# A change to a kernel

A Trainium2 kernel in raw Bass. Each change is traced through the code before it is run; then its result is given, and at the end why.

## The inputs

From the reference program:

~~~python
kernel_name = 'mk_xattn_seq_d4_seqx_r8_47f2be'
~~~

The reference program's inputs, by name, type and shape:

~~~text
x: float32 [4, 256, 128]
ctx_512: float32 [4, 256, 64]
mask_BxSxS_ik0: int32 [4, 256, 256]
mask_Bx1xS2_if1: int32 [4, 1, 256]
L0_xattn_norm_g: float32 [128]
L0_xattn_norm_b: float32 [128]
L0_xattn_sa_kv: float32 [6, 128, 2048]
L0_xattn_sa_q: float32 [6, 128, 1024]
L0_xattn_sa_ow: float32 [6, 1024, 128]
L0_xattn_sa_ob: float32 [6, 128]
L0_xattn_ca_kv: float32 [6, 64, 2048]
L0_xattn_ca_q: float32 [6, 128, 1024]
L0_xattn_ca_ow: float32 [6, 1024, 128]
L0_xattn_ca_ob: float32 [6, 128]
L0_xattn_ff_w1: float32 [6, 128, 512]
L0_xattn_ff_b1: float32 [6, 512]
L0_xattn_ff_w2: float32 [6, 512, 128]
L0_xattn_ff_b2: float32 [6, 128]
L0_xattn_pre_g: float32 [6, 128]
L0_xattn_pre_b: float32 [6, 128]
L1_xattn_Wq: float32 [128, 128]
L1_xattn_bq: float32 [128]
L1_xattn_Wk: float32 [64, 128]
L1_xattn_bk: float32 [128]
L1_xattn_Wv: float32 [64, 128]
L1_xattn_bv: float32 [128]
L1_xattn_Wo: float32 [128, 128]
L1_xattn_bo: float32 [128]
L2_xattn_Wq: float32 [128, 128]
L2_xattn_bq: float32 [128]
L2_xattn_Wk: float32 [64, 128]
L2_xattn_bk: float32 [128]
L2_xattn_Wv: float32 [64, 128]
L2_xattn_bv: float32 [128]
L2_xattn_gamma: float32 [128]
L2_xattn_beta: float32 [128]
L3_xattn_Wq: float32 [128, 128]
L3_xattn_bq: float32 [128]
L3_xattn_Wk: float32 [64, 128]
L3_xattn_bk: float32 [128]
L3_xattn_Wv: float32 [64, 128]
L3_xattn_bv: float32 [128]
L3_xattn_Wo: float32 [128, 128]
L3_xattn_bo: float32 [128]
~~~

## The kernel

This version passes the check below. Parts that the changes do not touch are left out, as marked.

~~~python
from contextlib import ExitStack
import concourse.bass as bass
from concourse import mybir
F32 = mybir.dt.float32
F32R = mybir.dt.float32r
I32 = mybir.dt.int32
ALU = mybir.AluOpType
ACT = mybir.ActivationFunctionType
B, S, TD, SD = 4, 256, 128, 64
LAYERS, H, D, FF = 6, 16, 64, 512
P = 128
RT = S // P
PAIRS = H // 2
SELF = B * PAIRS
STEPS = 2 * SELF
LEAD = 3
CUT = PAIRS
MASKED = -float(2 ** 100)
EPS, EPS2 = 1e-5, 1e-6
# ... lines 20 to 28 stand in the diff
        for c in range(2 * RT):
            start = (STEPS if next_layers("v", b, c) else 0) + PAIRS * b + PAIRS // 2 * (c // RT)
# ... lines 31 to 34 left out
        end = SELF + PAIRS * (b + 1) + 1
        out.append(("norm_mlp", b, 0, end + 2, end + 2))
        out += [("mlp_up", b, c, end + 3 + c, end + 3 + c) for c in range(2)]
# ... lines 38 to 44 stand in the diff
    for s in steps:
        can = [f for f in left if f[3] <= s]
        if can:
# ... lines 48 to 50 left out
            plan[s] = f[:3]
    assert not left, left
# ... lines 53 to 62 stand in the diff
LAST.update(zip([s for s in LAST_RANGE if s > SELF + 1 and s not in LAST],
                [("context", b, net) for net in range(3) for b in range(B)]))
assert len([f for f in LAST.values() if f[0] == "context"]) == 3 * B
OUTS = {PAIRS * (b + 1) + 1 + (SELF if kind == "cross_out" else 0): (kind, b, 0)
# ... lines 67 to 72 stand in the diff
        self.layer, self.steps, self.plan = layer, steps, plan
        self.order = [plan[s] for s in sorted(plan)]
        self.fillers_before, self.norms_before, self.adds_before = fillers_before, norms_before, adds_before
        self.turns_before, self.folds_before = turns_before, folds_before
        self.residual_at = {} if plan is WARM else {
            **OUTS, **{s: f for s, f in plan.items() if f[0] in RESIDUAL}}
        self.residual = [self.residual_at[s] for s in sorted(self.residual_at)]
        self.normed = [f for f in self.residual if plan is not LAST or f[0] != "mlp_down"]
        self.turns = [f for f in self.order if f[0].startswith("norm")]
# ... lines 82 to 87 stand in the diff
        return self.adds_before + self.residual.index(f)
    def norm_of(self, f):
        return self.norms_before + self.normed.index(f)
    def outs(self, f):
        return self.layer * len(OUTS) + [OUTS[s] for s in sorted(OUTS)].index(f)
    def turn(self, f):
        return self.turns_before + self.turns.index(f)
    def fold(self, f):
        return self.folds_before + self.folds.index(f)
    def rows_ready(self, f):
        if self.plan is WARM:
            return f[1] + 1
        if f[0] == "norm_self" and f[1] >= 2:
            return self.norms_before
        source = {"norm_cross": "self_out", "norm_mlp": "cross_out", "norm_self": "mlp_down"}[f[0]]
        return self.norm_of((source, f[1], 0)) + 1
    def count(self, used, s, before, order):
        here = [order.index(f) for step, f in self.plan.items() if f in used and step < s]
        return before + max((i + 1 for i in here), default=0)
    def taken(self, used, s):
        return self.count(used, s, self.fillers_before, self.order)
    def turned(self, used, s):
        return self.count(used, s, self.turns_before, self.turns)
# ... lines 111 to 131 left out
    return order.index((net, b)) + 1
def behind(s):
# ... lines 134 to 150 stand in the diff
def wait_apart(engine, semaphore, n, passed):
    engine.wait_ge(semaphore, n)
    engine.sem_inc(passed, 1)
def decoder_kernel(nc, t, out):
    ctx = ExitStack()
    with ctx:
        def sb(name, shape, dt=F32):
            return ctx.enter_context(nc.sbuf_tensor(name, shape, dt))
        def sem(name):
            return ctx.enter_context(nc.semaphore(name))
        x = sb("x", [P, B, RT, TD])
        z = sb("z", [P, B, RT, TD])
# ... lines 163 to 170 stand in the diff
        attT = sb("attT", [P, 2, S])
        neg_self = sb("neg_self", [P, B, RT, S])
        neg_cross = sb("neg_cross", [P, B, S])
        neg_none = sb("neg_none", [P, S])
        ident = sb("ident", [P, P])
        srcT = sb("srcT", [P, B, S])
# ... lines 177 to 189 stand in the diff
        c_hi = sb("c_hi", [P, PAIRS, 2 * SD], F32R)
        c_lo = sb("c_lo", [P, PAIRS, 2 * SD], F32R)
        fold_o = sb("fold_o", [P, PAIRS, TD])
# ... lines 193 to 218 left out
        e_sum = sb("e_sum", [P, B, RT])
        e_inv = sb("e_inv", [P, B, RT])
# ... lines 221 to 231 stand in the diff
        out_ps = ctx.enter_context(nc.psum_tensor("out_ps", [P, 512], F32))
        q_ps = ctx.enter_context(nc.psum_tensor("q_ps", [P, 2, S], F32))
# ... lines 234 to 279 stand in the diff
            q.dma_start(rows[:, 0, :], row.partition_broadcast(P)).then_inc(attw_loaded, 16)
            q.dma_start(cw_qT, t["ca_qT"][l].rearrange(pairs, r=P)).then_inc(attw_loaded, 16)
            q.dma_start(cw_o, t["ca_ow"][l].rearrange(pairs, r=P)).then_inc(attw_loaded, 16)
            blocks(q, cw_kT, t["ca_kvT"][l], 0, SD, attw_loaded)
# ... lines 284 to 294 left out
        block = ctx.enter_context(nc.Block())
        @block.sync
# ... lines 297 to 303 stand in the diff
                         t["mask_self"].rearrange("b (r p) k -> p b r k", p=P)).then_inc(masks_loaded, 16)
            sp.dma_start(neg_cross[:, :, :].bitcast(I32).rearrange("p b k -> p (b k)"),
                         t["mask_cross"].rearrange("b a k -> a (b k)").partition_broadcast(P)).then_inc(masks_loaded, 16)
            for j in range(2):
                sp.dma_start(srcT[j * SD:(j + 1) * SD, :, :], t["srcT"][:, :, :]).then_inc(ctx_loaded, 16)
            sp.dma_start(src[:, :, :, :], t["ctx"].rearrange("b (r p) d -> p b r d", p=P)).then_inc(ctx_loaded, 16)
            sp.wait_ge(cw_zeroed, 2)
            load_attw(sp, 0)
            load_mlp(sp, 0)
            for n, name in enumerate(("L1", "L2", "L3")):
                sp.dma_start(e_wq[:, n, :], t[name + "_Wq"]).then_inc(e_loaded, 16)
                sp.dma_start(e_wk[:, n, :], t[name + "_Wk"]).then_inc(e_loaded, 16)
                sp.dma_start(e_wv[:, n, :], t[name + "_Wv"]).then_inc(e_loaded, 16)
                for i, bias in enumerate(("_bq", "_bk", "_bv")):
                    sp.dma_start(e_bqkv[:, n, i:i + 1], col(name + bias)).then_inc(e_loaded, 16)
            sp.dma_start(e_wo[:, 0, :], t["L1_Wo"]).then_inc(e_loaded, 16)
            sp.dma_start(e_wo[:, 1, :], t["L3_Wo"]).then_inc(e_loaded, 16)
# ... lines 321 to 323 left out
            with sp.Fori(0, LAYERS - 1) as l:
# ... lines 325 to 327 left out
                wait_apart(sp, scores_ready, 2 * seg.pair(41), waits_passed)
                wait_apart(sp, bias_added, seg.adds_before + B, waits_passed)
                load_attw(sp, l + 1)
                wait_apart(sp, scores_ready, 2 * seg.pair(73), waits_passed)
                wait_apart(sp, bias_added, seg.adds_before + NORMS, waits_passed)
                load_mlp(sp, l + 1)
            for b in range(B):
                sp.wait_ge(E["x"], nth("x", 2, b))
                sp.dma_start(out[b].rearrange("(r p) d -> p r d", p=P), x[:, b]).then_inc(stored, 16)
            sp.wait_ge(stored, 16 * B)
        E_DMAS = 3 * 6 + 2 + 5
        @block.tensor
        def _(pe):
            def head_scores(seg, s, j):
                layer_s = s % STEPS
# ... lines 343 to 356 stand in the diff
                cross, b, c = layer_s >= SELF, layer_s % SELF // PAIRS, layer_s % PAIRS
                wait(pe, q_taken, seg.pair(s))
# ... lines 359 to 379 stand in the diff
                                                 probs[:, 2 * (s % 2) + j, r, k * P:(k + 1) * P], ident[:, :])
                mm.then_inc(turned_ready, 1)
# ... lines 382 to 394 stand in the diff
                mm.then_inc(att_ready, 1)
            def output(seg, s):
                layer_s = s % STEPS
                cross, c = layer_s >= SELF, layer_s % PAIRS
                pe.wait_ge(att_taken, seg.pair(s) + 1)
                if c == 0:
                    wait(pe, out_taken, seg.layer * len(OUTS) + s // PAIRS)
                    if not cross:
                        pe.wait_ge(attw_loaded, 16 * ATTW_DMAS * (seg.layer + s // STEPS + 1))
                w = fold_o if cross else w_o
                for r in range(RT):
                    mm = nc.tensor.matmul(out_ps[:, r * P:(r + 1) * P], attT[:, s % 2, r * P:(r + 1) * P], w[:, c, :],
                                          start=(c == 0 and r == 0), stop=(c == PAIRS - 1 and r == RT - 1))
                if c == PAIRS - 1:
                    mm.then_inc(out_ready, 1)
            def filler(seg, f, weights, bank=None):
                kind, b, c = f
                if bank is None:
                    bank = proj[:, :]
                    wait(pe, proj_taken, seg.filler(f))
                if kind in ("norm_self", "norm_cross", "norm_mlp"):
                    pe.wait_ge(z_ready, weights)
                    for r in range(RT):
                        mm = nc.tensor.transpose(bank[:, r * P:(r + 1) * P], z[:, b, r, :], ident[:, :])
                elif kind == "v":
                    half, r = c // RT, c % RT
                    if weights is not None:
                        pe.wait_ge(v_split, weights[0])
                        pe.wait_ge(tn_ready, weights[1])
# ... lines 424 to 434 stand in the diff
                        mm = nc.tensor.matmul(bank[:, i * P:(i + 1) * P], cw_qT[:, 4 * c + i, :],
                                              cw_kT[:, 4 * c + i, :], start=True, stop=True)
                elif kind == "fold_o":
                    pe.wait_ge(attw_loaded, weights)
                    for i in range(4):
                        mm = nc.tensor.matmul(bank[:, i * P:(i + 1) * P], cw_vT[:, 4 * c + i, :],
                                              cw_o[:, 4 * c + i, :], start=True, stop=True)
                elif kind == "context":
                    if weights:
                        pe.wait_ge(e_loaded, weights)
                    nc.tensor.matmul(bank[:, 0:S], e_wk[:, c, :], srcT[0:SD, b, :], start=True, stop=True)
                    for r in range(RT):
                        mm = nc.tensor.matmul(bank[:, S + r * P:S + (r + 1) * P], srcT[0:SD, b, r * P:(r + 1) * P],
                                              e_wv[:, c, :], start=True, stop=True)
                elif kind == "mlp_up":
                    pe.wait_ge(up_split, weights[0])
                    pe.wait_ge(tn_ready, weights[1])
                    for j in range(2):
                        cols = slice((2 * c + j) * P, (2 * c + j + 1) * P)
                        for i, (w, tn) in enumerate(((up_hi, tn_hi), (up_hi, tn_lo), (up_lo, tn_hi))):
                            mm = nc.tensor.matmul(bank[:, j * S:(j + 1) * S], w[:, cols], tn[:, b, :],
                                                  start=(i == 0), stop=(i == 2))
                elif kind == "mlp_down":
                    for r in range(RT):
                        for i in range(FF // P):
                            mm = nc.tensor.matmul(bank[:, r * P:(r + 1) * P], upT[:, i, r * P:(r + 1) * P],
                                                  w_down[:, i, :], start=(i == 0), stop=(i == FF // P - 1))
                mm.then_inc(proj_ready, 1)
            def weights_of(seg, s, f):
                kind, b, c = f
                if kind.startswith("norm"):
# ... lines 466 to 473 stand in the diff
                    return 16 * ATTW_DMAS * (seg.layer + 1)
                if kind == "mlp_up":
                    return seg.layer + 1, seg.turned([("norm_mlp", b, 0)], s)
                return None
            def stage(net, name, b):
                if name == "rows":
                    if net:
                        pe.wait_ge(E["x"], nth("x", net - 1, b))
                    else:
                        pe.wait_ge(proj_taken, last_segment().filler(("mlp_down", b, 0)) + 1)
                    for r in range(RT):
                        mm = nc.tensor.transpose(e_a[b][:, 0, r * P:(r + 1) * P], x[:, b, r, :], ident[:, :])
                    mm.then_inc(E["rows_ps"], 1)
# ... lines 487 to 490 left out
                elif name == "scores":
                    pe.wait_ge(E["query"], nth("query", net, b))
                    for r in range(RT):
                        at = slice(r * P, (r + 1) * P)
                        lhs, rhs = (e_kT[:, B + b, at], e_qT[:, b, :]) if net == 1 else (
                            e_qT[:, b, at], e_kT[:, net * B + b, :])
                        mm = nc.tensor.matmul(e_b[b][:, r, :], lhs, rhs, start=True, stop=True)
                    mm.then_inc(E["scores_ps"], 1)
                elif name == "turn" and net != 1:
                    pe.wait_ge(E["norm"], nth("norm", net, b))
                    for k in range(RT):
                        for r in range(RT):
                            mm = nc.tensor.transpose(e_a[b][:, k, r * P:(r + 1) * P],
                                                     e_probs[:, b * RT + r, k * P:(k + 1) * P], ident[:, :])
                    mm.then_inc(E["turned_ps"], 1)
                elif name == "values":
                    pe.wait_ge(E["turned"], nth("turned", net, b))
                    for k in range(RT):
                        mm = nc.tensor.matmul(e_b[b][:, 0, :], e_v[:, (net * B + b) * RT + k, :],
                                              e_probsT[:, b * RT + k, :], start=(k == 0), stop=(k == RT - 1))
                    mm.then_inc(E["values_ps"], 1)
                elif name == "out" and net == 1:
                    pe.wait_ge(E["norm"], nth("norm", net, b))
                    for r in range(RT):
                        for k in range(RT):
                            mm = nc.tensor.matmul(e_a[b][:, 0, r * P:(r + 1) * P],
# ... lines 517 to 519 left out
                elif name == "out":
                    pe.wait_ge(E["values"], nth("values", net, b))
                    for r in range(RT):
                        mm = nc.tensor.matmul(e_a[b][:, 0, r * P:(r + 1) * P], e_aT[:, b, r * P:(r + 1) * P],
                                              e_wo[:, net // 2, :], start=True, stop=True)
                    mm.then_inc(E["out_ps"], 1)
            def steps(seg, final=False):
                for s in seg.steps:
# ... lines 528 to 537 left out
                    if s in seg.plan:
                        filler(seg, seg.plan[s], weights_of(seg, s, seg.plan[s]))
                    if not (final and s > STEPS) and not (seg.plan is WARM and s == STEPS):
                        pair_values(seg, s - 1)
                    for e in behind(s) if final else []:
# ... lines 543 to 560 stand in the diff
            with pe.Fori(0, LAYERS - 1) as l:
                steps(body_segment(l))
            steps(last_segment(), final=True)
        @block.scalar
        def _(act):
            def exps(seg, s, j):
                act.wait_ge(shifted, seg.pair(s) * 2 + j + 1)
                slot = 2 * (s % 2) + j
                for r in range(RT):
                    e = nc.scalar.activation(probs[:, slot, r, :], scores[:, j, r, :], ACT.Exp,
# ... lines 571 to 586 stand in the diff
                act.wait_ge(proj_ready, n + 1)
                quarters = bank[:, :].rearrange("p (a b) -> p a b", a=4)
                if kind.startswith("norm"):
                    if kind == "norm_mlp":
                        act.wait_ge(mlp_loaded, 16 * MLP_DMAS * (layer + 1))
                    gb = pre_gb if kind == "norm_mlp" else norm_gb
                    for dst in (tnT[:, :], tn_hi[:, b, :]):
                        a = nc.scalar.activation(dst, bank[:, 0:S], ACT.Identity, scale=gb[:, 0:1], bias=gb[:, 1:2])
                    a.then_inc(proj_taken, 1)
                elif kind == "mlp_up":
                    for i in range(2):
# ... lines 598 to 606 stand in the diff
                    nc.scalar.activation(e_kT[:, c * B + b, :], bank[:, 0:S], ACT.Identity, bias=e_bqkv[:, c, 1:2])
                    nc.scalar.activation(e_v[:, (c * B + b) * RT:(c * B + b + 1) * RT, :], halves(bank[:, :])[:, 1, :],
                                         ACT.Copy).then_inc(proj_taken, 1)
                elif kind == "fold_o":
                    nc.scalar.activation(fold_o[:, 4 * c:4 * c + 4, :], quarters, ACT.Copy).then_inc(proj_taken, 1)
                elif kind == "v":
                    nc.scalar.activation(v[:, b % 2, c % RT, (c // RT) * 512:(c // RT + 1) * 512], bank[:, :],
                                         ACT.Copy).then_inc(proj_taken, 1)
            def stage(net, name, b):
                if name == "rows":
                    act.wait_ge(E["rows_ps"], nth("rows_ps", net, b))
                    nc.scalar.activation(e_xT[:, b, :], e_a[b][:, 0, :], ACT.Copy).then_inc(E["rowsT"], 1)
# ... lines 619 to 628 left out
                elif name == "turn" and net != 1:
                    act.wait_ge(E["turned_ps"], nth("turned_ps", net, b))
                    nc.scalar.activation(e_probsT[:, b * RT:(b + 1) * RT, :], e_a[b], ACT.Copy).then_inc(E["turned"], 1)
# ... lines 632 to 635 left out
            def steps(seg, final=False):
                for s in seg.steps:
                    if s > seg.steps[0] and not (final and s > STEPS + 1) and not (seg.plan is WARM and s == STEPS + 1):
                        take_att(seg, s - 2)
                    heads = not (final and s >= STEPS - 1)
                    if heads:
                        exps(seg, s + 1, 0)
                    if not (final and s >= STEPS - LEAD):
# ... lines 644 to 649 stand in the diff
                        stage(*e)
                if not final:
# ... lines 652 to 670 left out
        def _(dve):
            def shift(seg, s, j):
                layer_s = s % STEPS
                cross, b = layer_s >= SELF, layer_s % SELF // PAIRS
                slot = 2 * (s % 2) + j
                wait_apart(dve, scores_ready, seg.pair(s) * 2 + j + 1, waits_passed)
                for r in range(RT):
                    d = nc.vector.tensor_tensor_reduce(
                        out=scores[:, j, r, :], in0=scores[:, j, r, :],
                        in1=neg_cross[:, b, :] if cross else neg_self[:, b, r, :], scale=-SCALE, scalar=3e38,
                        op0=ALU.add, op1=ALU.min, accum_out=min_u[:, slot, r:r + 1])
                d.then_inc(shifted, 1)
            def invert(seg, s, j):
# ... lines 684 to 711 stand in the diff
                d = nc.vector.tensor_tensor(lo, whole, hi.bitcast(F32), ALU.subtract)
                if ready is not None:
                    d.then_inc(ready, 1)
            def split_v(part, layer):
# ... lines 716 to 722 stand in the diff
                at = slice(part * 256, (part + 1) * 256)
                split(w_up[:, at], up_hi[:, at], up_lo[:, at], up_hi_ready, up_split if part == 1 else None,
                      2 * layer + part)
            def stats(b, n):
# ... lines 727 to 729 left out
                wait_apart(dve, bn_ready, n + 1, waits_passed)
# ... lines 731 to 735 left out
            def add(seg, f):
                if f[0] == "mlp_down":
                    ready, taken, n, bank = proj_ready, proj_taken, seg.filler(f), proj
                else:
                    ready, taken, n, bank = out_ready, out_taken, seg.outs(f), out_ps
# ... lines 741 to 746 left out
            def stage(net, name, b):
                if name == "rows" and net == 1:
                    dve.wait_ge(proj_taken, last_segment().filler(("context", b, net)) + 1)
                    for r in range(RT):
                        at = (B + b) * RT + r
# ... lines 752 to 794 left out
            def steps(seg, final=False):
                for s in seg.steps:
                    heads = not (final and s >= STEPS - 1)
                    turns = not (final and s >= STEPS)
                    f = seg.plan.get(s, ("",))
# ... lines 800 to 811 stand in the diff
                        invert(seg, s + 1, 1)
                    if f[0] in SPLIT:
# ... lines 814 to 819 stand in the diff
                        split_up(s - SPLIT_UP, seg.layer)
                    if s in seg.residual_at:
                        add(seg, seg.residual_at[s])
# ... lines 823 to 834 stand in the diff
            for m in (neg_self[:, :, :, :].rearrange("p a b c -> p (a b c)"), neg_cross[:, :, :].rearrange("p a b -> p (a b)")):
                nc.vector.tensor_scalar(m, m.bitcast(I32), 0, MASKED, ALU.is_equal, ALU.mult).then_inc(neg_ready, 1)
            dve.wait_ge(neg_ready, 3)
            for j in range(2):
                shift(seg, STEPS, j)
# ... lines 840 to 845 stand in the diff
            dve.wait_ge(ctx_loaded, 16 * 3)
            split(srcT[:, :, :], src_hi[:, :, :], src_lo[:, :, :], src_hi_ready, src_split, 0)
# ... lines 848 to 853 left out
        def _(pool):
            def scale_probs(seg, s, j):
                slot = 2 * (s % 2) + j
                wait_apart(pool, inv_ready, seg.pair(s) * 2 + j + 1, waits_passed)
                for r in range(RT):
# ... lines 859 to 864 stand in the diff
                wait_apart(pool, rstd_ready, n + 1, waits_passed)
                for r in range(RT):
                    g = nc.gpsimd.tensor_scalar(z[:, b, r, :], x[:, b, r, :], mean_var[:, b, r, 0:1],
                                                rstd[:, b, r:r + 1], ALU.subtract, ALU.mult)
                g.then_inc(z_ready, 1)
            def split_tn(n_filler, b):
                pool.wait_ge(proj_taken, n_filler + 1)
                nc.gpsimd.tensor_tensor(tn_lo[:, b, :], tnT[:, :], tn_hi[:, b, :].bitcast(F32), ALU.subtract
                                        ).then_inc(tn_ready, 1)
            def add_bias(seg, f):
                kind, b, _ = f
                i = RESIDUAL.index(kind)
                if i == 0:
                    pool.wait_ge(attw_loaded, 16 * ATTW_DMAS * (seg.layer + 1))
# ... lines 879 to 900 left out
            def steps(seg, final=False):
                for s in seg.steps:
                    f = seg.residual_at.get(s)
                    if f:
# ... lines 905 to 910 stand in the diff
                    if f in seg.normed:
                        normalise(f[1], seg.norm_of(f))
                    if seg.plan is WARM and s in WARM_NORMS:
# ... lines 914 to 920 left out
            for w in (cw_kT, cw_vT):
                nc.gpsimd.memset(w, 0.0).then_inc(cw_zeroed, 1)
            nc.gpsimd.memset(neg_none[:, :], 0.0).then_inc(neg_ready, 1)
            pool.wait_ge(half_ready, 1)
# ... lines 925 to 932 stand in the diff
                steps(body_segment(l))
            pool.wait_ge(e_loaded, 16 * E_DMAS)
            steps(last_segment(), final=True)
def kernel(**inputs):
    import numpy as np
    import concourse.bacc as bacc
    from concourse.bass_utils import run_bass_kernel_spmd
# ... lines 940 to 947 stand in the diff
    for net, names in (("L1", ("Wq", "bq", "Wk", "bk", "Wv", "bv", "Wo", "bo")),
# ... lines 949 to 962 left out
~~~

## The check

Each version is built for the chip and then run in the instruction-level simulator with its race detector on. The run must end, and the outputs must be finite and agree with the reference within bounds. A version can fail by a data race, a semaphore race, a deadlock, NaN or inf, wrong values, a read of memory that it has not written, or a refusal by the build. The simulator fills memory that was never written with NaN and refuses most reads of bytes that still belong to an earlier tile. The race detector takes semaphore waits and drains, with what follows from them, as order. Queue order serves between TensorE's matmuls and transposes, except in the row-tile case below; on another engine it does not order a compute instruction's write after an earlier compute instruction's read, whatever the distance. It also counts as data races, when nothing orders them, two engines on one PSUM bank and 32-partition quadrant, reads included; two matmuls from different row tiles of one tiling mode into one bank and quadrant; and two Pool instructions in which different Q7 cores both read or both write the same 16 partitions, the cores being counted from each operand's start partition. A wait on an engine's compute instruction covers its earlier compute instructions. Most reads of SBUF or PSUM bytes last written under another tensor's name are refused, padding included.

## Change 1, to the kernel above

~~~diff
--- before.py
+++ after.py
@@ -20,9 +20,9 @@
 SCALE = D ** -0.5
 SCALE1 = TD ** -0.5
 RESIDUAL = ("self_out", "cross_out", "mlp_down")
-SPLIT = ("fold_a", "fold_q")
+SPLIT = ("fold_q",)
 def next_layers(kind, b, c):
-    return kind == "fold_a" or kind == "norm_self" and b < 2 or kind == "v" and (b == 0 or b == 1 and c < RT)
+    return kind == "norm_self" and b < 2 or kind == "v" and (b == 0 or b == 1 and c < RT)
 def body_fillers():
     out = []
     for b in range(B):
@@ -38,7 +38,6 @@
         out.append(("mlp_down", b, 0, end + 5, end + 5))
         out.append(("norm_self", b, 0) + ((end + 7, end + 7) if b < 2 else (CUT + 1, PAIRS * b - LEAD - 2)))
     out += [("fold_q", 0, c, 10, 27) for c in range(2)] + [("fold_o", 0, c, 30, 33) for c in range(2)]
-    out += [("fold_a", 0, c, 34, 59) for c in range(PAIRS // 2)]
     return out
 def place(fillers, steps):
     plan, left = {}, list(fillers)
@@ -53,10 +52,10 @@
     return plan
 STEP_RANGE = range(CUT, CUT + STEPS)
 PLAN = place(body_fillers(), STEP_RANGE)
-START = [("fold_a", 0, 0), ("fold_a", 0, 1), ("fold_a", 0, 2), ("norm_self", 0, 0), ("v", 0, 0), ("v", 0, 1)]
+START = [("norm_self", 0, 0), ("v", 0, 0), ("v", 0, 1)]
 WARM_RANGE = range(STEPS, STEPS + CUT)
 WARM = {STEPS + i: f for i, f in enumerate(
-    [("fold_a", 0, 3), ("norm_self", 1, 0), ("v", 0, 2), ("v", 0, 3), ("v", 1, 0), ("v", 1, 1)])}
+    [("norm_self", 1, 0), ("v", 0, 2), ("v", 0, 3), ("v", 1, 0), ("v", 1, 1)])}
 WARM_NORMS = {STEPS + 2: 2, STEPS + 4: 3}
 LAST = {s: f for s, f in PLAN.items() if not next_layers(*f)}
 LAST_RANGE = range(CUT, max(LAST) + 1)
@@ -67,6 +66,7 @@
         for kind in ("self_out", "cross_out") for b in range(B)}
 NORMS = 3 * B
 SPLIT_V = 27
+SPLIT_QK = {34 + 3 * i: i for i in range(PAIRS)}
 SPLIT_UP = 22
 class Segment:
     def __init__(self, layer, steps, plan, fillers_before, norms_before, adds_before, turns_before, folds_before):
@@ -82,6 +82,8 @@
         self.folds = [f for f in self.order if f[0] in SPLIT]
     def pair(self, s):
         return self.layer * STEPS + s
+    def self_pair(self, s):
+        return (self.layer + s // STEPS) * SELF + s % STEPS
     def filler(self, f):
         return self.fillers_before + self.order.index(f)
     def adds(self, f):
@@ -134,17 +136,17 @@
     t = (s - ROUNDS_FROM) * ROUNDS_A_STEP
     rounds = [] if t < 0 else ROUNDS[t:] if s == LAST_RANGE[-1] else ROUNDS[t:t + ROUNDS_A_STEP]
     return [e for r in rounds for e in r]
-N_BODY, TURNS_BODY, FOLDS_BODY = len(PLAN), NORMS, PAIRS // 2 + 2
+N_BODY, TURNS_BODY, FOLDS_BODY = len(PLAN), NORMS, 2
 N_WARM = len(START) + len(WARM)
 def warm_segment():
-    return Segment(-1, WARM_RANGE, WARM, len(START), B, 0, 1, len([f for f in START if f[0] in SPLIT]))
+    return Segment(-1, WARM_RANGE, WARM, len(START), B, 0, 1, 0)
 def body_segment(layer):
     return Segment(layer, STEP_RANGE, PLAN, layer * N_BODY + N_WARM, layer * NORMS + B, layer * NORMS,
-                   layer * TURNS_BODY + 2, layer * FOLDS_BODY + PAIRS // 2)
+                   layer * TURNS_BODY + 2, layer * FOLDS_BODY)
 def last_segment():
     n = LAYERS - 1
     return Segment(n, LAST_RANGE, LAST, n * N_BODY + N_WARM, n * NORMS + B, n * NORMS, n * TURNS_BODY + 2,
-                   n * FOLDS_BODY + PAIRS // 2)
+                   n * FOLDS_BODY)
 def wait(engine, semaphore, n):
     if not isinstance(n, int) or n > 0:
         engine.wait_ge(semaphore, n)
@@ -163,8 +165,8 @@
         tnT = sb("tnT", [P, S])
         tn_hi = sb("tn_hi", [P, B, S], F32R)
         tn_lo = sb("tn_lo", [P, B, S], F32R)
-        q_hi = sb("q_hi", [P, 4, 2, S], F32R)
-        q_lo = sb("q_lo", [P, 4, 2, S], F32R)
+        qk = sb("qk", [P, 4, 2, 2, S], F32R)
+        k_lo = sb("k_lo", [P, 4, 2, S], F32R)
         v = sb("v", [P, 2, RT, H * D])
         probs = sb("probs", [P, 4, RT, S])
         probsT = sb("probsT", [P, 4, RT, S])
@@ -177,13 +179,11 @@
         src_hi = sb("src_hi", [P, B, S], F32R)
         src_lo = sb("src_lo", [P, B, S], F32R)
         src = sb("src", [P, B, RT, SD])
-        w_qT = sb("w_qT", [P, PAIRS, TD])
-        w_kT = sb("w_kT", [P, PAIRS, 2 * TD])
-        w_v = sb("w_v", [P, H * D])
+        w_qkv = sb("w_qkv", [P, 3, H * D])
+        qk_hi = sb("qk_hi", [P, 2, H * D], F32R)
+        qk_lo = sb("qk_lo", [P, 2, H * D], F32R)
         v_hi = sb("v_hi", [P, H * D], F32R)
         v_lo = sb("v_lo", [P, H * D], F32R)
-        a_hi = sb("a_hi", [P, PAIRS, 2 * TD], F32R)
-        a_lo = sb("a_lo", [P, PAIRS, 2 * TD], F32R)
         w_o = sb("w_o", [P, PAIRS, TD])
         cw = sb("cw", [P, 4, PAIRS, TD])
         cw_qT, cw_kT, cw_vT, cw_o = (cw[:, i] for i in range(4))
@@ -221,11 +221,12 @@
         part = lambda a, lo, n, m: a[:, lo:lo + n * m].rearrange("p (n m) -> p n m", m=m)
         cw_flat = cw[:, :, :, :].rearrange("p a b c -> p (a b c)")
         e_v = part(v[:, :, :, :].rearrange("p a b c -> p (a b c)"), 0, 3 * B * RT, TD)
-        e_probs = part(w_kT[:, :, :].rearrange("p a b -> p (a b)"), 0, B * RT, S)
+        qkv_flat = w_qkv[:, :, :].rearrange("p a b -> p (a b)")
+        e_probs = part(qkv_flat, 0, B * RT, S)
         e_probsT = part(cw_flat, 0, B * RT, S)
         e_xT = part(cw_flat, 2 * B * S, B, S)
         e_qT = part(cw_flat, 3 * B * S, B, S)
-        e_aT = part(w_qT[:, :, :].rearrange("p a b -> p (a b)"), 0, B, S)
+        e_aT = part(qkv_flat, B * RT * S, B, S)
         scores = ctx.enter_context(nc.psum_tensor("scores", [P, 2, RT, S], F32))
         turned = ctx.enter_context(nc.psum_tensor("turned", [P, 2, RT, S], F32))
         att = ctx.enter_context(nc.psum_tensor("att", [P, 512], F32))
@@ -234,46 +235,45 @@
         proj = ctx.enter_context(nc.psum_tensor("proj", [P, 512], F32))
         halves = lambda a: a.rearrange("p (a b) -> p a b", a=RT)
         flat = lambda a: a.rearrange("p a b -> p (a b)")
-        start_banks = [flat(scores[:, 0]), flat(scores[:, 1]), flat(turned[:, 0]), flat(turned[:, 1]),
-                       att[:, :], out_ps[:, :]]
+        start_banks = [flat(turned[:, 0]), att[:, :], out_ps[:, :]]
         e_a = [turned[:, 0], turned[:, 1], halves(att[:, :]), halves(out_ps[:, :])]
         e_b = [scores[:, 0], scores[:, 1], q_ps[:, :, :], halves(proj[:, :])]
         x_loaded, consts_loaded, masks_loaded = sem("x_loaded"), sem("consts_loaded"), sem("masks_loaded")
         ctx_loaded, e_loaded = sem("ctx_loaded"), sem("e_loaded")
         self_loaded, attw_loaded, mlp_loaded = sem("self_loaded"), sem("attw_loaded"), sem("mlp_loaded")
         ident_zeroed, ident_ready = sem("ident_zeroed"), sem("ident_ready")
-        w_kT_zeroed, cw_zeroed, neg_ready = sem("w_kT_zeroed"), sem("cw_zeroed"), sem("neg_ready")
+        cw_zeroed, neg_ready, k_lo_zeroed = sem("cw_zeroed"), sem("neg_ready"), sem("k_lo_zeroed")
         half_ready = sem("half_ready")
         scores_ready, turned_ready, att_ready, proj_ready = (
             sem("scores_ready"), sem("turned_ready"), sem("att_ready"), sem("proj_ready"))
         out_ready, out_taken = sem("out_ready"), sem("out_taken")
         proj_taken = sem("proj_taken")
         q_ready, q_hi_taken, q_taken = sem("q_ready"), sem("q_hi_taken"), sem("q_taken")
+        k_doubled = sem("k_doubled")
+        qk_hi_ready, qk_split = sem("qk_hi_ready"), sem("qk_split")
         fold_hi_taken = sem("fold_hi_taken")
         tn_ready = sem("tn_ready")
         v_hi_ready, v_split, up_hi_ready, up_split = sem("v_hi_ready"), sem("v_split"), sem("up_hi_ready"), sem("up_split")
         src_hi_ready, src_split = sem("src_hi_ready"), sem("src_split")
         shifted = sem("shifted")
         exp_done, inv_ready, probs_ready = sem("exp_done"), sem("inv_ready"), sem("probs_ready")
-        turned_taken, att_taken = sem("turned_taken"), sem("att_taken")
+        turned_taken = [sem("turned0_taken"), sem("turned1_taken")]
+        att_taken = sem("att_taken")
         bn_ready, mv_ready, var_ready, rstd_ready, z_ready = (
             sem("bn_ready"), sem("mv_ready"), sem("var_ready"), sem("rstd_ready"), sem("z_ready"))
         bias_added = sem("bias_added")
         waits_passed = sem("waits_passed")
         E = {n: sem("e_" + n) for n in SIGNALLED}
         stored = sem("stored")
-        SELF_DMAS, ATTW_DMAS, MLP_DMAS = 4, 8, 7
+        SELF_DMAS, ATTW_DMAS, MLP_DMAS = 2, 8, 7
         pairs = "(c r) m -> r c m"
         def blocks(q, w, kvT, first, size, loaded):
             heads = kvT[first:first + H * D].rearrange("(c h r) m -> h r c m", h=2, r=D)
             for j in range(2):
                 q.dma_start(w[j * D:(j + 1) * D, :, j * size:(j + 1) * size], heads[j]).then_inc(loaded, 16)
-        def load_self(q, l, zeroed=None):
-            q.dma_start(w_qT[:, :, :], t["sa_qT"][l].rearrange(pairs, r=P)).then_inc(self_loaded, 16)
-            if zeroed is not None:
-                q.wait_ge(zeroed, 1)
-            blocks(q, w_kT, t["sa_kT"][l], 0, TD, self_loaded)
-            q.dma_start(w_v[:, :], t["sa_kv"][l][:, H * D:2 * H * D]).then_inc(self_loaded, 16)
+        def load_self(q, l):
+            q.dma_start(w_qkv[:, 0, :], t["sa_q"][l]).then_inc(self_loaded, 16)
+            q.dma_start(w_qkv[:, 1:3, :], t["sa_kv"][l].rearrange("r (a m) -> r a m", a=2)).then_inc(self_loaded, 16)
         def load_attw(q, l):
             row = t["sa_ob"][l:l + 1, :] if isinstance(l, int) else t["sa_ob"][bass.ds(l, 1), :]
             q.dma_start(w_o[:, :, :], t["sa_ow"][l].rearrange(pairs, r=P)).then_inc(attw_loaded, 16)
@@ -297,7 +297,7 @@
         def _(sp):
             sp.dma_start(x[:, :, :, :], t["x"].rearrange("b (r p) d -> p b r d", p=P)).then_inc(x_loaded, 16)
             col = lambda n: t[n].rearrange("(r a) -> r a", a=1)
-            load_self(sp, 0, w_kT_zeroed)
+            load_self(sp, 0)
             sp.dma_start(norm_gb[:, 0:1], col("norm_g")).then_inc(consts_loaded, 16)
             sp.dma_start(norm_gb[:, 1:2], col("norm_b")).then_inc(consts_loaded, 16)
             sp.dma_start(neg_self[:, :, :, :].bitcast(I32),
@@ -343,14 +343,14 @@
                 cross, b, c = layer_s >= SELF, layer_s % SELF // PAIRS, layer_s % PAIRS
                 if j == 0:
                     pe.wait_ge(q_taken, seg.pair(s) + 1)
+                    if not cross:
+                        pe.wait_ge(k_doubled, seg.self_pair(s) + 1)
                 wait(pe, exp_done, (seg.pair(s) - 1) * 2 + j + 1)
+                keys = (src_hi[:, b, :], src_lo[:, b, :]) if cross else (qk[:, s % 4, 1, j, :], k_lo[:, s % 4, j, :])
                 for r in range(RT):
-                    at = slice(r * P, (r + 1) * P)
-                    hi, lo = q_hi[:, s % 4, j, at], q_lo[:, s % 4, j, at]
-                    passes = [(hi, src_hi), (hi, src_lo)] if cross else [(hi, tn_hi), (hi, tn_lo), (lo, tn_hi)]
-                    for i, (q, k) in enumerate(passes):
-                        mm = nc.tensor.matmul(scores[:, j, r, :], q, k[:, b, :],
-                                              start=(i == 0), stop=(i == len(passes) - 1))
+                    for i, k in enumerate(keys):
+                        mm = nc.tensor.matmul(scores[:, j, r, :], qk[:, s % 4, 0, j, r * P:(r + 1) * P], k,
+                                              start=(i == 0), stop=(i == 1))
                 mm.then_inc(scores_ready, 1)
             def queries(seg, s, waited=False):
                 layer_s = s % STEPS
@@ -359,21 +359,20 @@
                 if c == 0 and not waited:
                     kind = "norm_cross" if cross else "norm_self"
                     pe.wait_ge(tn_ready, seg.turned([(kind, b, 0)], s - LEAD))
-                    if b == 0:
-                        folds = [("fold_q", 0, i) for i in range(2)] if cross else [
-                            ("fold_a", 0, i) for i in range(PAIRS // 2)]
-                        pe.wait_ge(proj_taken, seg.taken(folds, s - LEAD))
-                if seg.plan is WARM and c == PAIRS - 2:
-                    pe.wait_ge(proj_taken, seg.taken([("fold_a", 0, 3)], s - LEAD))
-                for j in range(1 if cross else 2):
-                    w_hi, w_lo = (c_hi[:, c, :], c_lo[:, c, :]) if cross else (
-                        w[:, c, j * TD:(j + 1) * TD] for w in (a_hi, a_lo))
+                    if cross and b == 0:
+                        pe.wait_ge(proj_taken, seg.taken([("fold_q", 0, i) for i in range(2)], s - LEAD))
+                if not cross and b == 0 and c % 2 == 0:
+                    pe.wait_ge(qk_split, (seg.layer + s // STEPS) * PAIRS + c + 2)
+                cols = slice(c * P, (c + 1) * P)
+                weights = [(c_hi[:, c, :], c_lo[:, c, :])] if cross else [
+                    (qk_hi[:, i, cols], qk_lo[:, i, cols]) for i in range(2)]
+                for j, (w_hi, w_lo) in enumerate(weights):
                     for i, (w, tn) in enumerate(((w_hi, tn_hi), (w_hi, tn_lo), (w_lo, tn_hi))):
                         mm = nc.tensor.matmul(q_ps[:, j, :], w, tn[:, b, :], start=(i == 0), stop=(i == 2))
                 mm.then_inc(q_ready, 1)
             def pair_turn(seg, s, j):
                 pe.wait_ge(probs_ready, seg.pair(s) * 2 + j + 1)
-                wait(pe, turned_taken, (seg.pair(s) - 1) * 2 + j + 1)
+                wait(pe, turned_taken[j], seg.pair(s))
                 for k in range(RT):
                     for r in range(RT):
                         mm = nc.tensor.transpose(turned[:, j, k, r * P:(r + 1) * P],
@@ -382,13 +381,14 @@
             def pair_values(seg, s):
                 layer_s = s % STEPS
                 cross, b, c = layer_s >= SELF, layer_s % SELF // PAIRS, layer_s % PAIRS
-                pe.wait_ge(turned_taken, (seg.pair(s) + 1) * 2)
+                for taken in turned_taken:
+                    pe.wait_ge(taken, seg.pair(s) + 1)
                 wait(pe, att_taken, seg.pair(s))
                 if not cross and c % (PAIRS // 2) == 0:
                     half = c // (PAIRS // 2)
                     pe.wait_ge(proj_taken, seg.taken([("v", b, half * RT + i) for i in range(RT)], s + 1))
                 for k in range(RT):
-                    for j in range(2):
+                    for j in (0, 1) if k == 0 else (1, 0):
                         val = src[:, b, k, :] if cross else v[:, b % 2, k, (2 * c + j) * D:(2 * c + j + 1) * D]
                         mm = nc.tensor.matmul(att[j * D:(j + 1) * D, 0:S], val, probsT[:, 2 * (s % 2) + j, k, :],
                                               start=(k == 0), stop=(k == RT - 1))
@@ -424,11 +424,6 @@
                     rows_at, cols = slice(r * P, (r + 1) * P), slice(half * 512, (half + 1) * 512)
                     for i, (tn, w) in enumerate(((tn_hi, v_hi), (tn_hi, v_lo), (tn_lo, v_hi))):
                         mm = nc.tensor.matmul(bank[:, :], tn[:, b, rows_at], w[:, cols], start=(i == 0), stop=(i == 2))
-                elif kind == "fold_a":
-                    pe.wait_ge(self_loaded, weights)
-                    for i in range(2):
-                        mm = nc.tensor.matmul(bank[:, i * S:(i + 1) * S], w_qT[:, 2 * c + i, :], w_kT[:, 2 * c + i, :],
-                                              start=True, stop=True)
                 elif kind == "fold_q":
                     pe.wait_ge(attw_loaded, weights)
                     for i in range(4):
@@ -466,8 +461,6 @@
                     return seg.rows_ready(f)
                 if kind == "v":
                     return (seg.layer + (2 if next_layers(*f) else 1), seg.turned([("norm_self", b, 0)], s)) if c == 0 else None
-                if kind == "fold_a":
-                    return 16 * SELF_DMAS * (seg.layer + 2)
                 if kind == "context":
                     return 16 * E_DMAS if b == c == 0 else None
                 if kind.startswith("fold"):
@@ -543,18 +536,16 @@
                         stage(*e)
             pe.wait_ge(ident_ready, 1)
             first = warm_segment()
-            start_needs = {"fold_a": 16 * SELF_DMAS, "norm_self": 1, "v": (1, 1)}
-            for n, f in enumerate(START[:4]):
-                filler(None, f, start_needs[f[0]], start_banks[n])
-            pe.wait_ge(proj_taken, 4)
+            filler(None, START[0], 1, start_banks[0])
             pe.wait_ge(tn_ready, 1)
             queries(first, STEPS, waited=True)
             queries(first, STEPS + 1)
+            pe.wait_ge(k_lo_zeroed, 1)
             head_scores(first, STEPS, 0)
             head_scores(first, STEPS, 1)
             queries(first, STEPS + 2)
-            for n, f in enumerate(START[4:]):
-                filler(None, f, start_needs[f[0]] if n == 0 else None, start_banks[4 + n])
+            for n, f in enumerate(START[1:]):
+                filler(None, f, (1, 1) if n == 0 else None, start_banks[1 + n])
             steps(first)
             pe.wait_ge(ctx_loaded, 16 * 3)
             pe.wait_ge(src_split, 1)
@@ -571,16 +562,18 @@
                                              bias=min_u[:, slot, r:r + 1], scale=-1.0,
                                              accum_out=row_sum[:, slot, r:r + 1])
                 e.then_inc(exp_done, 1)
+            def take_turned(seg, s):
+                act.wait_ge(turned_ready, (seg.pair(s) + 1) * 2)
+                nc.scalar.activation(probsT[:, 2 * (s % 2) + 1, :, :], turned[:, 1, :, :], ACT.Copy
+                                     ).then_inc(turned_taken[1], 1)
             def take_att(seg, s):
                 act.wait_ge(att_ready, seg.pair(s) + 1)
                 nc.scalar.activation(attT[:, s % 2, :], att[:, 0:S], ACT.Copy).then_inc(att_taken, 1)
             def take_q(seg, s):
                 act.wait_ge(q_ready, seg.pair(s) + 1)
-                if s % STEPS >= SELF:
-                    for j in range(2):
-                        a = nc.scalar.activation(q_hi[0:SD, s % 4, j, :], q_ps[j * SD:(j + 1) * SD, 0, :], ACT.Copy)
-                else:
-                    a = nc.scalar.activation(q_hi[:, s % 4, :, :], q_ps[:, :, :], ACT.Copy)
+                n = 1 if s % STEPS >= SELF else 2
+                for j in range(2):
+                    a = nc.scalar.activation(qk[0:SD, s % 4, 0:n, j, :], q_ps[j * SD:(j + 1) * SD, 0:n, :], ACT.Copy)
                 a.then_inc(q_hi_taken, 1)
             def take(n, f, layer, bank=proj[:, :]):
                 kind, b, c = f
@@ -598,9 +591,6 @@
                         a = nc.scalar.activation(upT[:, 2 * c + i, :], bank[:, i * S:(i + 1) * S], ACT.Relu,
                                                  bias=b_up[:, 2 * c + i:2 * c + i + 1])
                     a.then_inc(proj_taken, 1)
-                elif kind == "fold_a":
-                    nc.scalar.activation(a_hi[:, 2 * c:2 * c + 2, :], halves(bank[:, :]), ACT.Copy
-                                         ).then_inc(fold_hi_taken, 1)
                 elif kind == "fold_q":
                     nc.scalar.activation(c_hi[:, 4 * c:4 * c + 4, :], quarters, ACT.Copy).then_inc(fold_hi_taken, 1)
                 elif kind == "context":
@@ -644,6 +634,8 @@
                         take_q(seg, s + LEAD)
                     if heads:
                         exps(seg, s + 1, 1)
+                    if not (final and s >= STEPS):
+                        take_turned(seg, s)
                     if s in seg.plan and seg.plan[s][0] not in RESIDUAL:
                         take(seg.filler(seg.plan[s]), seg.plan[s], seg.layer)
                     for e in behind(s) if final else []:
@@ -684,28 +676,22 @@
                 slot = 2 * (s % 2) + j
                 dve.wait_ge(exp_done, seg.pair(s) * 2 + j + 1)
                 nc.vector.reciprocal(row_inv[:, slot, :], row_sum[:, slot, :]).then_inc(inv_ready, 1)
-            def take_turned(seg, s, j):
-                dve.wait_ge(turned_ready, seg.pair(s) * 2 + j + 1)
-                nc.vector.tensor_copy(probsT[:, 2 * (s % 2) + j, :, :], turned[:, j, :, :]).then_inc(turned_taken, 1)
+            def take_turned(seg, s):
+                dve.wait_ge(turned_ready, seg.pair(s) * 2 + 1)
+                nc.vector.tensor_copy(probsT[:, 2 * (s % 2), :, :], turned[:, 0, :, :]).then_inc(turned_taken[0], 1)
             def take_q(seg, s):
                 dve.wait_ge(q_hi_taken, seg.pair(s) + 1)
-                if s % STEPS >= SELF:
+                for i in range(1 if s % STEPS >= SELF else 2):
                     for j in range(2):
-                        d = nc.vector.tensor_tensor(q_hi[SD:P, s % 4, j, :], q_ps[j * SD:(j + 1) * SD, 0, :],
-                                                    q_hi[0:SD, s % 4, j, :].bitcast(F32), ALU.subtract)
-                else:
-                    d = nc.vector.tensor_tensor(q_lo[:, s % 4, :, :], q_ps[:, :, :], q_hi[:, s % 4, :, :].bitcast(F32),
-                                                ALU.subtract)
+                        lo = k_lo[0:SD, s % 4, j, :] if i else qk[SD:P, s % 4, 0, j, :]
+                        d = nc.vector.tensor_tensor(lo, q_ps[j * SD:(j + 1) * SD, i, :],
+                                                    qk[0:SD, s % 4, i, j, :].bitcast(F32), ALU.subtract)
                 d.then_inc(q_taken, 1)
-            def split_fold(n_fold, f, bank=proj[:, :]):
-                kind, _, c = f
+            def split_fold(n_fold, f):
                 dve.wait_ge(fold_hi_taken, n_fold + 1)
-                if kind == "fold_a":
-                    at, hi, lo, ps = slice(2 * c, 2 * c + 2), a_hi, a_lo, halves(bank)
-                else:
-                    at, hi, lo, ps = slice(4 * c, 4 * c + 4), c_hi, c_lo, bank.rearrange("p (a b) -> p a b", a=4)
-                nc.vector.tensor_tensor(lo[:, at, :], ps, hi[:, at, :].bitcast(F32), ALU.subtract
-                                        ).then_inc(proj_taken, 1)
+                at = slice(4 * f[2], 4 * f[2] + 4)
+                nc.vector.tensor_tensor(c_lo[:, at, :], proj[:, :].rearrange("p (a b) -> p a b", a=4),
+                                        c_hi[:, at, :].bitcast(F32), ALU.subtract).then_inc(proj_taken, 1)
             def split(whole, hi, lo, hi_ready, ready, n):
                 nc.vector.tensor_copy(hi, whole).then_inc(hi_ready, 1)
                 dve.wait_ge(hi_ready, n + 1)
@@ -716,7 +702,12 @@
                 if part == 0:
                     dve.wait_ge(self_loaded, 16 * SELF_DMAS * (layer + 1))
                 at = slice(part * 256, (part + 1) * 256)
-                split(w_v[:, at], v_hi[:, at], v_lo[:, at], v_hi_ready, v_split if part == 3 else None, 4 * layer + part)
+                split(w_qkv[:, 2, at], v_hi[:, at], v_lo[:, at], v_hi_ready, v_split if part == 3 else None, 4 * layer + part)
+            def split_qk(part, layer):
+                if part == 0:
+                    dve.wait_ge(self_loaded, 16 * SELF_DMAS * (layer + 1))
+                i, at = part % 2, slice(part // 2 * 256, (part // 2 + 1) * 256)
+                split(w_qkv[:, i, at], qk_hi[:, i, at], qk_lo[:, i, at], qk_hi_ready, qk_split, PAIRS * layer + part)
             def split_up(part, layer):
                 if part == 0:
                     dve.wait_ge(mlp_loaded, 16 * MLP_DMAS * (layer + 1))
@@ -800,12 +791,9 @@
                     if heads:
                         shift(seg, s + 1, 0)
                         shift(seg, s + 1, 1)
-                    if turns:
-                        take_turned(seg, s, 0)
-                    if heads:
                         invert(seg, s + 1, 0)
                     if turns:
-                        take_turned(seg, s, 1)
+                        take_turned(seg, s)
                     if not (final and s >= STEPS - LEAD):
                         take_q(seg, s + LEAD)
                     if heads:
@@ -814,6 +802,8 @@
                         split_fold(seg.fold(f), f)
                     if seg.plan is PLAN and s - SPLIT_V in range(4):
                         split_v(s - SPLIT_V, seg.layer + 1)
+                    if seg.plan is PLAN and s in SPLIT_QK:
+                        split_qk(SPLIT_QK[s], seg.layer + 1)
                     if seg.plan is WARM and s in WARM_NORMS:
                         stats(WARM_NORMS[s], WARM_NORMS[s])
                     if s - SPLIT_UP in range(2):
@@ -823,12 +813,15 @@
                     for e in behind(s) if final else []:
                         stage(*e)
             nc.vector.memset(minus_half[:, :], -0.5).then_inc(half_ready, 1)
-            nc.vector.memset(w_kT[:, :, :], 0.0).then_inc(w_kT_zeroed, 1)
             dve.wait_ge(x_loaded, 16)
             stats(0, 0)
             seg = warm_segment()
-            for n in range(3):
-                split_fold(n, START[n], start_banks[n])
+            for part in range(4):
+                split_qk(part, 0)
+            dve.wait_ge(neg_ready, 1)
+            for i in range(4):
+                d = nc.vector.tensor_copy(k_lo[SD:P, i, :, :], neg_none[SD:P, :].unsqueeze(1).to_broadcast([SD, 2, S]))
+            d.then_inc(k_lo_zeroed, 1)
             take_q(seg, STEPS)
             take_q(seg, STEPS + 1)
             dve.wait_ge(masks_loaded, 32)
@@ -840,6 +833,8 @@
             take_q(seg, STEPS + 2)
             for j in range(2):
                 invert(seg, STEPS, j)
+            for part in range(4, PAIRS):
+                split_qk(part, 0)
             for i in range(4):
                 split_v(i, 0)
             stats(1, 1)
@@ -859,6 +854,13 @@
                     g = nc.gpsimd.tensor_scalar(probs[:, slot, r, :], probs[:, slot, r, :], row_inv[:, slot, r:r + 1],
                                                 1.0, ALU.mult, ALU.mult)
                 g.then_inc(probs_ready, 1)
+            def double(seg, s, in_front):
+                last, n = in_front
+                wait_apart(pool, last, n, waits_passed)
+                wait_apart(pool, q_hi_taken, seg.pair(s) + 1, waits_passed)
+                nc.gpsimd.tensor_scalar(qk[SD:P, s % 4, 1, :, :], qk[0:SD, s % 4, 1, :, :].bitcast(F32), 1.0, 1.0,
+                                        ALU.mult, ALU.mult).then_inc(k_doubled, 1)
+                wait_apart(pool, k_doubled, seg.self_pair(s) + 1, waits_passed)
             def normalise(b, n):
                 pool.wait_ge(var_ready, n + 1)
                 nc.gpsimd.tensor_tensor(rstd[:, b, :], var_eps[:, b, :], minus_half[:, :], ALU.pow).then_inc(rstd_ready, 1)
@@ -905,6 +907,9 @@
                         add_bias(seg, f)
                     if not (final and s >= STEPS - 1):
                         scale_probs(seg, s + 1, 0)
+                    if (s + LEAD) % STEPS < SELF and not (final and s >= STEPS - LEAD):
+                        double(seg, s + LEAD, (probs_ready, seg.pair(s + 1) * 2 + 1))
+                    if not (final and s >= STEPS - 1):
                         scale_probs(seg, s + 1, 1)
                     if seg.plan.get(s, ("",))[0].startswith("norm"):
                         split_tn(seg.filler(seg.plan[s]), seg.plan[s][1])
@@ -925,8 +930,11 @@
             normalise(0, 0)
             split_tn(START.index(("norm_self", 0, 0)), 0)
             seg = warm_segment()
+            double(seg, STEPS, (tn_ready, 1))
+            double(seg, STEPS + 1, (k_doubled, 1))
             scale_probs(seg, STEPS, 0)
             scale_probs(seg, STEPS, 1)
+            double(seg, STEPS + 2, (probs_ready, 2))
             normalise(1, 1)
             steps(seg)
             with pool.Fori(0, LAYERS - 1) as l:
@@ -940,8 +948,8 @@
     a = {k: np.asarray(v) for k, v in inputs.items()}
     data = {"x": a["x"], "ctx": a["ctx_512"], "srcT": a["ctx_512"].transpose(2, 0, 1),
             "mask_self": a["mask_BxSxS_ik0"], "mask_cross": a["mask_Bx1xS2_if1"],
-            "sa_qT": a["L0_xattn_sa_q"].transpose(0, 2, 1), "sa_kT": a["L0_xattn_sa_kv"][:, :, :H * D].transpose(0, 2, 1),
-            "ca_qT": a["L0_xattn_ca_q"].transpose(0, 2, 1), "ca_kvT": a["L0_xattn_ca_kv"].transpose(0, 2, 1)}
+            "sa_q": a["L0_xattn_sa_q"],
+                        "ca_qT": a["L0_xattn_ca_q"].transpose(0, 2, 1), "ca_kvT": a["L0_xattn_ca_kv"].transpose(0, 2, 1)}
     for n in ("norm_g", "norm_b", "sa_kv", "sa_ow", "sa_ob", "ca_ow", "ca_ob", "ff_w1", "ff_b1", "ff_w2",
               "ff_b2", "pre_g", "pre_b"):
         data[n] = a["L0_xattn_" + n]
~~~

### Trace

1. Hunks in order.
- Plan: `fold_a` leaves `SPLIT`, `body_fillers`, `START` (now 3) and `WARM` (now 5). `SPLIT_QK` and `self_pair` are added, and fold counts become 2 per layer.
- SBUF: `q_hi`, `q_lo`, `w_qT`, `w_kT`, `w_v`, `a_hi`, `a_lo` go. `qk`, `k_lo`, `w_qkv`, `qk_hi`, `qk_lo` come. `e_probs` and `e_aT` move onto `w_qkv`; `start_banks` becomes turned0, att, out_ps.
- Semaphores: `k_lo_zeroed`, `k_doubled`, `qk_hi_ready`, `qk_split`, and `turned_taken` split in two. `SELF_DMAS` is 2.
- PE: `head_scores`, `queries`, `pair_turn`, `pair_values` order, startup.
- ACT: a `take_turned` for j=1, and `take_q` into `qk`.
- DVE: `take_turned` for j=0, `take_q`, `split_qk`, the zero fill, and an earlier `invert`.
- Pool: `double`. Host: `sa_q` replaces two transposes.

2. Space. Removed: 4+8+4+8+8+8+8 = 48 KiB. Added: `qk` 16, `k_lo` 8, `w_qkv` 12, `qk_hi` 8, `qk_lo` 8 = 52 KiB, so growth is 4096 bytes. The printed tensors now total about 170.5 KiB. Lines 193 to 218 are left out, so no exact total can be formed. Sizes inferred from uses (`w_up` and halves 6, `w_down` 2, `upT` 4, `e_kT` 12, net weights 5.5, `rows` 1.5) give near 202 KiB against about 208 usable. Likely enough, with a little doubt.

3. Values. Self scores use the stack `[q_hi; q_lo]` against `[k_hi; k_hi]`, then `[k_lo; 0]`: q_hi·k_hi + q_lo·k_hi + q_hi·k_lo. Those are the three wanted terms. Cross uses `src_hi`, `src_lo`, loaded twice by `srcT[j * SD:...]`, as before. Columns `c*P` hold heads 2c and 2c+1, and `q_ps[j*SD:...]` picks head 2c+j. `sa_kv` as (a m) puts keys in `w_qkv[:, 1]` and values in `[:, 2]`. These agree.

4. Are the zeros written before PE reads them? DVE waits `neg_ready` 1. Only Pool's `memset(neg_none)` can supply it, because DVE's own increments come later on DVE. Four copies fill `k_lo[SD:P]`, and PE waits `k_lo_zeroed` before the first scores. `take_q` later writes only `k_lo[0:SD]`. Closed.

5. `split_qk`. Part p covers i = p%2 and columns 256·(p//2). For c=0 PE needs parts 0,1: wait 2. For c=2 wait 4, for c=6 wait 8. At startup parts 0–3 precede queries 64–66 (c up to 2), and parts 4–7 follow `invert(STEPS)`, needing nothing later from PE. In the body, steps 34, 37 … 55 split the next layer; the last self query s=31 is issued at step 28 and consumed through `q_hi_taken`, which DVE waits on in `take_q`. At step 61 PE waits (layer+1)·8+2, already reachable. DVE rewriting `qk_hi` after its own earlier reads is ordered through `qk_split` → PE → scores → `shift`.

6. Reload of `w_qkv`: the gating wait is in lines 325–327, left out. The old readers (`fold_a`) ended at step 38, or 64 in the warm-up; the new splits end at step 55, or in startup.

7. `double` on Pool. Cores 0–3 read partitions 0–63 and write 64–127, so different cores meet the same partitions as neighbouring instructions. The Trainium skill's GPSIMD page warns that consecutive Pool instructions are no barrier between cores. In front stands `wait_apart(pool, last, n, ...)`: in step s that is `probs_ready` ≥ 2·pair(s+1)+1, exactly the preceding `scale_probs(s+1,0)`. Behind stands the wait on `k_doubled`. Startup values: `tn_ready` 1, then `k_doubled` 1 (self_pair(64) = 0), then `probs_ready` 2 after two scalings. Each names the last Pool instruction issued. Closed.

8. Slot reuse of `qk` (s%4). At step s, ACT writes slot s+3 after `exps(s+1,0)`, so scores(s−1) have finished; Pool and DVE follow through `q_hi_taken`. Pool's read of `k_hi` precedes `k_doubled`, which PE waits before scores; ACT's next write is later than the exponent of those scores. Concurrent DVE and Pool writes go to i=0 and i=1, disjoint. Cross never reads the upper i=1 half.

9. `turned`. Each j is 2·256·4 = 2 KiB, one bank, so DVE on j=0 and ACT on j=1 do not collide. PE waits `turned_taken[j]` ≥ pair(s) and `pair_values` waits both. Does DVE overwrite `probsT` under `pair_values(s-2)`? That is issued in step s−1, before `pair_turn(s,0)`, whose increment DVE awaits. ACT awaits `att_ready` in `take_att(s-2)` first.

10. Did removing DVE's wait on turned j=1 lose an order? `exps(s+1,1)` overwrites `probs` read by `pair_turn(s-1,1)`: ACT's own `take_turned(s-1)` waited both. `invert(s+1,0)`, now earlier, overwrites `row_inv` read by `scale_probs(s-1,0)`: DVE's `take_turned(s-1)` in the step before waited on a turn that follows `probs_ready(s-1,0)`. `invert(s+1,1)` comes after `take_turned(s)`, whose increment follows `pair_turn(s-1,1)` on PE. All three survive.

11. Cycles. Pool's `double(s+3)` needs ACT `take_q(s+3)`, which precedes `exps(s+1,1)`, and PE queries(s+3), which need `q_taken` from DVE step s−1. ACT `take_turned(s)` needs `probs_ready(s)`, from Pool step s−1. Scores need a doubling from steps before. PE's order in lines 528–537 is left out, but no printed wait points backwards. At startup PE runs norm, queries 64, 65, scores 64, queries 66, v; DVE and Pool follow that order.

12. Startup banks. `START[0]` in turned0 is read before `tn_ready`. The two v results in att and out_ps are covered by `pair_values` waiting `proj_taken` 3 (`len(START)`). ACT's startup, lines 652–670, is left out and unchanged; whether it indexes `START` generically cannot be seen.

13. `pair_values` order 0,1 then 1,0: the j outputs lie in different quadrants, so each `start` clears only its own bits, as the Trainium skill's PSUM page states. The last matmul still carries the increment. Operands: DVE's `take_q` reads one PSUM and one SBUF input, and Pool touches SBUF only. Legal.

14. Forecast: no fault found. The riskiest new access is `double`'s cross-partition write, closed by the waits before it and `wait_apart(pool, k_doubled, ...)` behind it. The remaining doubts are the unseen ACT startup, the `w_qkv` reload gate and the space total. A pass is expected.

Verdict before the run: it passes the check (chance of passing: 77 in 100).

### Result

The version passed the check.

## Why change 1 passed

A near version failed with a data race:

~~~text
RaceCondition: Serialization hazard (Pool instruction with Q7 core 0 writing SBUF partitions 64-79 then Pool instruction with Q7 core 4 writing SBUF partitions 64-79): the earlier instruction is Pool instruction #16 and engine Pool is only synchronized with Pool instructions through #15 when the current instruction issues; two Q7 cores both reading, or both writing, the same 16 SBUF partitions at the same time can corrupt data and hang the Pool engine (seen on trn2 hardware). Make the Pool engine wait for the earlier instruction's completion before it issues the current one.
Earlier instruction:
[cut]
~~~

From that version to this one:

~~~diff
--- before.py
+++ after.py
@@ -855,8 +855,11 @@
                                                 1.0, ALU.mult, ALU.mult)
                 g.then_inc(probs_ready, 1)
-            def double(seg, s):
+            def double(seg, s, in_front):
+                last, n = in_front
+                wait_apart(pool, last, n, waits_passed)
                 wait_apart(pool, q_hi_taken, seg.pair(s) + 1, waits_passed)
                 nc.gpsimd.tensor_scalar(qk[SD:P, s % 4, 1, :, :], qk[0:SD, s % 4, 1, :, :].bitcast(F32), 1.0, 1.0,
                                         ALU.mult, ALU.mult).then_inc(k_doubled, 1)
+                wait_apart(pool, k_doubled, seg.self_pair(s) + 1, waits_passed)
             def normalise(b, n):
                 pool.wait_ge(var_ready, n + 1)
@@ -906,5 +909,5 @@
                         scale_probs(seg, s + 1, 0)
                     if (s + LEAD) % STEPS < SELF and not (final and s >= STEPS - LEAD):
-                        double(seg, s + LEAD)
+                        double(seg, s + LEAD, (probs_ready, seg.pair(s + 1) * 2 + 1))
                     if not (final and s >= STEPS - 1):
                         scale_probs(seg, s + 1, 1)
@@ -928,9 +931,9 @@
             split_tn(START.index(("norm_self", 0, 0)), 0)
             seg = warm_segment()
-            double(seg, STEPS)
-            double(seg, STEPS + 1)
+            double(seg, STEPS, (tn_ready, 1))
+            double(seg, STEPS + 1, (k_doubled, 1))
             scale_probs(seg, STEPS, 0)
             scale_probs(seg, STEPS, 1)
-            double(seg, STEPS + 2)
+            double(seg, STEPS + 2, (probs_ready, 2))
             normalise(1, 1)
             steps(seg)
~~~

The easiest place to break is `double`, which reads `qk[0:SD, ...]` and writes `qk[SD:P, ...]` on Pool. The rule comes from the message: two Q7 cores must not both write the same 16 partitions unless Pool waits for the earlier instruction. Cores are counted from the operand's start partition, so `double`'s core 0 writes partitions 64-79. A full-width Pool write such as `scale_probs` uses core 4 there, even though it writes another tensor. The GPSIMD page adds that consecutive Pool instructions are no barrier between cores.

The near version waited only for `q_hi_taken`. Its message has core 0 writing first and core 4 second, with Pool synchronized only through #15. So #16 is a `double`, likely `double(seg, STEPS + 1)` followed by `scale_probs(seg, STEPS, 0)`; the pair is cut.

The line that stops this order is `wait_apart(pool, k_doubled, seg.self_pair(s) + 1, waits_passed)` behind the instruction. The added `wait_apart(pool, last, n, waits_passed)` covers the opposite order, for example `scale_probs(s+1, 0)` before `double(s+3)`. No run lacking only that wait is shown: the near version lacked it too, but its message reports the other order. The values fit: `tn_ready` 1, `k_doubled` 1, `probs_ready` 2, and 2·pair(s+1)+1 inside a step.

On a chip. No chip run of this version is shown, and a pass in the simulator leaves that open.

The trace in hindsight. Step 7 decided it: it named the cores meeting on shared partitions and closed both orders with the waits before and after `double`. Recounted: removed 48 KiB, added 52 KiB, printed tensors about 170.5 KiB, `self_pair(64)` 0 in the warm segment, and the splits at steps 34 to 55.

Steps 6, 11 and 12 leaned on left-out lines (the reload gate, PE's step order, ACT's startup), and step 2's figure near 202 KiB on inferred sizes. The pass settles these doubts for the build and simulator only.

To carry over. When a Pool instruction whose output starts at partition 64 is put among full-width Pool instructions, check for a completion wait on the Pool instruction before it and on itself before the next, even where the tensors differ.
